# Five attention layers with dense experts, then a capacity-routed mixture of experts

A Trainium2 kernel in raw Bass, and a series of changes to it. Each change is traced through the code, then its result is given.

The first part runs 40 units, five layers of eight batch items, and `schedule()` gives all engines one common list of steps: each step has a slot of `PAIRS * u + n` and a rank inside the slot. Every engine walks that list in its own queue, and counting semaphores wrapped in `Signal` order the engines against each other. Projections go through four rotating PSUM banks; queries and keys are split into high and low parts in `SP` and stacked by DMA into a ring of three `QKS` buffers. Scores are formed once for the row maxima, which VectorE gathers in `MX` and turns into a shift, and again for the exponentials, which are mixed with a ring of three `V` buffers. The second part routes rows to eight experts of fixed capacity and normalises the result.

## The inputs

The reference program's inputs, by name, type and shape:

~~~text
x: float32 [8, 256, 256]
ctx_1024: float32 [8, 256, 256]
fside_BxSxS2_0: float32 [8, 256, 256]
mask_BxS2_bf1: bool [8, 256]
mask_BxSxS2_ik1: int32 [8, 256, 256]
L0_attn_W: float32 [768, 256]
L0_attn_b: float32 [768]
L0_xattn_Wq: float32 [256, 256]
L0_xattn_Wk: float32 [256, 256]
L0_xattn_Wv: float32 [256, 256]
L0_xattn_Wo: float32 [256, 256]
L0_xattn_bo: float32 [256]
L0_xattn_g1: float32 [256]
L0_xattn_b1: float32 [256]
L0_xattn_g2: float32 [256]
L0_xattn_b2: float32 [256]
L0_ffn_n1_w: float32 [256]
L0_ffn_n2_w: float32 [256]
L0_ffn_wq: float32 [256, 256]
L0_ffn_wk: float32 [256, 256]
L0_ffn_wv: float32 [256, 256]
L0_ffn_wo: float32 [256, 256]
L0_ffn_qn_w: float32 [16]
L0_ffn_kn_w: float32 [16]
L0_ffn_gate_w: float32 [4, 256]
L0_ffn_e0_up: float32 [512, 256]
L0_ffn_e0_down: float32 [256, 512]
L0_ffn_e1_w1: float32 [512, 256]
L0_ffn_e1_w2: float32 [512, 256]
L0_ffn_e1_down: float32 [256, 512]
L0_ffn_e2_l1: float32 [512, 256]
L0_ffn_e2_l2: float32 [512, 512]
L0_ffn_e2_l3: float32 [512, 512]
L0_ffn_e2_l4: float32 [256, 512]
L0_ffn_e3_down: float32 [256, 256]
L0_ffn_e3_up: float32 [512, 256]
L0_ffn_e3_out: float32 [256, 512]
L1_attn_ln_w: float32 [256]
L1_attn_ln_b: float32 [256]
L1_attn_Wq: float32 [256, 256]
L1_attn_bq: float32 [256]
L1_attn_Wk: float32 [256, 256]
L1_attn_bk: float32 [256]
L1_attn_Wv: float32 [256, 256]
L1_attn_bv: float32 [256]
L1_attn_Wo: float32 [256, 256]
L1_attn_bo: float32 [256]
L1_xattn_wq_k: float32 [256, 256]
L1_xattn_wq_b: float32 [256]
L1_xattn_wk_k: float32 [256, 256]
L1_xattn_wk_b: float32 [256]
L1_xattn_wv_k: float32 [256, 256]
L1_xattn_wv_b: float32 [256]
L1_xattn_wo_k: float32 [256, 256]
L1_xattn_wo_b: float32 [256]
L1_ffn_wg: float32 [256, 8]
L1_ffn_w1: float32 [8, 256, 1024]
L1_ffn_b1: float32 [8, 1024]
L1_ffn_w2: float32 [8, 1024, 256]
L1_ffn_b2: float32 [8, 256]
~~~

## The kernel

This version passes the check below. Parts that the changes do not touch are left out, as marked.

~~~python
from contextlib import ExitStack
import numpy as np
import concourse.bass as bass
from concourse import mybir
F32 = mybir.dt.float32
F32R = mybir.dt.float32r
BF16 = mybir.dt.bfloat16
I32 = mybir.dt.int32
U32 = mybir.dt.uint32
U8 = mybir.dt.uint8
ALU = mybir.AluOpType
ACT = mybir.ActivationFunctionType
AX = mybir.AxisListType
P = 128
B, S, C = 8, 256, 256
H, D = 16, 16
CC = C // P
TT = S // P
PAIRS = H // 2
LAYERS = 5
UNITS = LAYERS * B
RING = 3
MSLOTS, ESLOTS, BANKS = 1, 1, 4
EXPERT_TILES = 8
VSTEP = 17
VROWS = 16 * VSTEP + 16
FFN, CTX = 2, 3
HID = 512
E1, DFF, CAP = 8, 1024, int(1.25 * B * S / 8)
KEEP = 192
SKIP = C - KEEP
Q_PARTS = (0, 0, 1)
K_PARTS = (0, 1, 0)
ROWS = D * len(Q_PARTS)
SHIFT = 2
HALF = P // 2
LOW = -1.0e30
CAUSAL = (0, 2)
class Signal:
    def __init__(self, name, sem, known, step=1):
        self.name, self.sem, self.known, self.step, self.count = name, sem, known, step, 0
    def __call__(self, *label):
        key = self.name, self.known["part"], label
        self.count += self.step
        assert self.known["pass"] or not label or key not in self.known, key
        self.known[key] = self.count
        return self.sem, self.step
    def at(self, *label):
        key = self.name, self.known["part"], label
        assert not self.known["pass"] or key in self.known, key
        return self.sem, self.known.get(key, self.step)
def build(nc, t, known):
    known["part"] = "first"
    outer = ExitStack()
    with outer:
        x5_dram = nc.dram_tensor("x5_rows", [B * S, C], F32, kind="Internal").ap()
        slots_dram = nc.dram_tensor("slot_rows", [E1 * CAP, C], F32, kind="Internal").ap()
        expert_dram = nc.dram_tensor("expert_rows", [E1 * CAP, C], F32, kind="Internal").ap()
        with ExitStack() as ctx:
            attention_layers(nc, outer, ctx, t, known, x5_dram)
        known["part"] = "routed"
        with ExitStack() as ctx:
            routed_mixture(nc, ctx, t, known, x5_dram, slots_dram, expert_dram)
ENDS, EXP, MAX, WEIGHT, OTHER, MIX = range(6)
def schedule():
    slots = {}
    def put(at, rank, *step):
        slots.setdefault(at, []).append((rank, step))
    BEFORE = {
        0: {-13: ["T"], -10: ["q"], -8: ["k"], -6: ["stack"], -4: ["v"]},
        1: {-17: ["context"], -14: ["centre"], -13: ["H"], -12: ["T"], -11: ["TC"], -10: ["q", "mask"], -9: ["xb"],
            -8: ["k"], -6: ["mask row", "stack"], -4: ["v"]},
        2: {-20: ["H"], -19: ["T"], -16: ["q"], -14: ["k"], -13: ["sums"], -11: ["spread"], -9: ["split"],
            -6: ["stack"], -4: ["v"]},
        3: {-20: ["H"], -19: ["T"], -16: ["q"], -14: ["k"], -12: ["swap"], -10: ["xb"], -9: ["split"],
            -6: ["stack"], -4: ["v"]},
        4: {-15: ["masks"], -14: ["keys"], -13: ["T"], -10: ["q"], -9: ["xb"], -8: ["k"],
            -6: ["stack"], -5: ["turn masks"], -3: ["v"], 5: ["group"]},
    }
    AFTER = {8: ["parts", "shift"], 21: ["y0", "y1"], 23: ["yT"], 26: ["w"], 27: ["norm"]}
    EXPERT = {27: ["scaled"], 28: ["Tf", "gate"], 29: ["route", "e0"], 30: ["e2a", "down0"], 31: ["e3a", "e2b"],
              32: ["e3b"], 33: ["e2c"], 34: ["down3", "e1a"], 35: ["e1b", "down2"], 36: ["down1"], 37: ["normf"]}
    LAST = {l: {"q": -9, "k": -7, "v": -3, "w": 27} for l in range(LAYERS)}
    LAST[2].update(q=-15, k=-13)
    LAST[3].update(q=-15, k=-13)
    for u in range(UNITS):
        l, b = divmod(u, B)
        at = lambda n: PAIRS * u + n
        for where in (BEFORE[l], AFTER):
            for n, steps in where.items():
                for step in steps:
                    if not (l == 2 and step == "norm"):
                        put(at(n), ENDS if step == "parts" else OTHER, step, u, 0)
        if l == 2:
            for n, steps in EXPERT.items():
                for step in steps:
                    put(at(n), OTHER, step, u, 0)
        if l == 4:
            put(at(28), OTHER, "out", u, 0)
        for p in range(PAIRS):
            put(at(p), MAX, "max", u, p)
            put(at(11 + p), EXP, "exp", u, p)
            if l == 4:
                put(at(11 + p), WEIGHT, "weight", u, p)
                put(at(13 + p), MIX, "mix", u, p)
            elif p % 2 == 1:
                put(at(12 + p), MIX, "mix", u, p)
        if b == B - 1 and l + 1 < LAYERS:
            for kind, n in LAST[l].items():
                if (l, kind) != (0, "w"):
                    put(at(n), OTHER, "reload", u, kind)
        if u < B - 1:
            put(at(-10), OTHER, "x", u + 1, 0)
        if 2 <= u < 2 + EXPERT_TILES:
            put(at(3), OTHER, "expert weights", u, u - 2)
    order = []
    for at in sorted(slots):
        order += [step for _, step in sorted(slots[at], key=lambda x: x[0])]
    return order
def attention_layers(nc, outer, ctx, t, known, x5_dram):
    def sb(name, shape, dt=F32):
        return ctx.enter_context(nc.sbuf_tensor(name, shape, dt))
    def semaphore(name):
        return outer.enter_context(nc.semaphore(name))
    def signal(name, step=1):
        return Signal(name, semaphore(name), known, step)
# ... lines 127 to 142 left out
    WEIGHT_OF = {kind: sb(f"weight_{kind}", [P, CC, C]) for kind in "qkvw"}
# ... lines 144 to 152 left out
    X = [sb(f"xb{b}", [P, TT, C]) for b in range(B)]
    HN = sb("h", [P, TT, C])
    HT = [sb(f"hT{k}", [P, CC, S]) for k in range(2)]
    HTF = sb("hTf", [P, CC, S])
    KT = [up1b[:, k, :].rearrange("p (c s) -> p c s", c=CC) for k in range(2)]
    QK = sb("qk", [P, 2, CC, S])
    CB = QK[:, 0, :, :]
    MASKS = [QK[:, n, :, :].bitcast(I32) for n in range(2)]
    TMP = sb("tmp", [P, 2, CC, S])
    SP = sb("split", [P, 4, CC * S], F32R)
    QKS = [sb(f"stack{k}", [P, PAIRS, 2, S], F32R) for k in range(RING)]
    V = [sb(f"v{k}", [P, TT, VROWS]) for k in range(RING)]
    PR = sb("probs", [P, 5, 2, TT, S])
    HID_A, HID_B = [sb(f"hidden{k}", [P, 4, S]) for k in range(2)]
    HID_C = PR[:, 4, :, :, :].rearrange("p a b c -> p (a b) c")
    O = sb("o", [P, 4, S])
    Y = sb("y", [P, TT, C])
    YT = sb("yT", [P, CC, S])
    T = [sb(f"t{k}", [P, TT, C]) for k in range(2)]
    NQ = [l2[:, k, 0:S].bitcast(BF16).rearrange("p (a s) -> p a s", a=TT) for k in range(RING)]
    NK = [l2[:, k, S:2 * S].bitcast(BF16).rearrange("p (a s) -> p a s", a=TT) for k in range(RING)]
    GP = [l3[:, k, :].rearrange("p (a s) -> p a s", a=TT) for k in range(2)]
    mr_u8 = sb("mr_u8", [1, S], U8)
    m_row = sb("m_row", [1, S], F32R)
    ST = [sb(f"ast{k}", [P, TT, 6]) for k in range(4)]
    MV = [sb(f"amv{k}", [P, TT, 2]) for k in range(4)]
    VE = [sb(f"ave{k}", [P, 3, TT]) for k in range(4)]
    RSTD = [sb(f"arstd{k}", [P, 3, TT]) for k in range(4)]
    RATIO = sb("ratio", [P, B, 2, TT])
    MX = sb("mx", [P, TT, 2, PAIRS])
    MB = sb("max_parts", [P, TT, 2, SHIFT, PAIRS])
    MT = sb("mT", [SHIFT * H, S], F32R)
    RS = sb("rs", [P, TT, H])
    NT = TMP[0:2 * H, 0, 0, :]
    GT = sb("gt", [P, 10, TT, 4])
    GM = sb("gmx", [P, 6, TT])
    MSLOT = [ctx.enter_context(nc.psum_tensor(f"mslot{i}", [P, 2, TT, S], F32)) for i in range(MSLOTS)]
    ESLOT = [ctx.enter_context(nc.psum_tensor(f"eslot{i}", [P, 2, TT, S], F32)) for i in range(ESLOTS)]
    BANK = [ctx.enter_context(nc.psum_tensor(f"bank{i}", [P, 2, S], F32)) for i in range(BANKS)]
# ... lines 192 to 215 left out
    consts_in = semaphore("consts_in")
    experts_in = semaphore("experts_in")
    COL = {n: i for i, n in enumerate(
        ["g1", "b1", "g2", "b2", "n1", "n2", "lw", "lb", "bqA", "bkA", "bqD", "bkD", "bqE", "bkE", "qn"])}
    GAIN = {1: ("g1", "b1"), 2: ("n1", None), 3: ("lw", "lb"), "f": ("n2", None)}
    QB = {0: "bqA", 3: "bqD", 4: "bqE"}
    KB = {0: "bkA", 3: "bkD", 4: "bkE"}
    def col(name, c=0):
        i = 2 * COL[name] + c
        return cols[:, i:i + 1]
    VROW = {0: 0, 3: 2, 4: 4}
    OROW = {1: 1, 3: 3, 4: 5}
    PROJ = {"q": lambda l: 3 * l, "k": lambda l: 3 * l + 1, "v": lambda l: 3 * l + 2, "w": lambda l: 14 + l}
# ... lines 229 to 235 left out
    def shift_rows(l):
        first = ROWS + (1 if l == 1 else 0)
        return first, first + SHIFT
    CONSTS = [(ident, "ident"), (rope_swap, "rope_swap"), (head_sum, "head_sum"), (head_spread, "head_spread"), (rope_cos, "rope_cos"),
              (rope_sin, "rope_sin"), (cols, "cols"), (gate, "gate"), (prefer, "prefer")]
    EXPERTS = [(up0, "up0"), (l1, "l1"), (l2, "l2"), (downs, "downs"), (down3, "down3"), (l3, "l3"), (up3, "up3"),
               (up1a, "up1a"), (up1b, "up1b")]
    with nc.Block() as block:
        @block.sync
        def _(sp):
            sp.dma_start(Y[:, 0, 0:P], t["causal_q"]).then_inc(consts_in, 16)
            sp.dma_start(Y[:, 1, 0:P], t["causal_k"]).then_inc(consts_in, 16)
            for dst, name in CONSTS:
                sp.dma_start(dst.ap(), t[name]).then_inc(consts_in, 16)
            sp.wait_ge(consts_in, 16 * (len(CONSTS) + 2))
        @block.gpsimd
        def _(pool):
            pool.memset(powers[:, 0:2, :], -0.5)
            pool.memset(powers[:, 2, :], 0.5)
            pool.memset(eps_col[:, :], eps_f)
            pool.memset(sum_cols[:, 0:D], 0.0)
            pool.memset(sum_cols[:, D:32], 1.0)
            for k in range(RING):
                pool.memset(V[k][:, :, :], 1.0)
        @block.vector
        def _(dve):
            for k in range(RING):
                dve.memset(QKS[k][:, :, 0, :].bitcast(F32), 1.0)
                for a in range(2):
                    dve.memset(QKS[k][HALF * a + 32:HALF * a + HALF, :, 1, :].bitcast(F32), 1.0)
            dve.wait_ge(consts_in, 16 * (len(CONSTS) + 2))
            dve.tensor_copy(ident_b[:, :], ident[:, :])
            dve.tensor_copy(causal_q[:, :], Y[:, 0, 0:P])
            dve.tensor_copy(causal_k[:, :], Y[:, 1, 0:P])
    block = ctx.enter_context(nc.Block())
    ORDER = schedule()
    def bank_of(*label):
        return BANK[known.get(("bank", label), 0)]
    def mixing(u, p):
        if layer(u) == 4 and p % 2 == 0:
            return mixed.at(u, p)
        return bank_filled.at("o", u, p // 2)
    def shift_transfer(u, a):
        first, end = shift_rows(layer(u))
        return (QKS[u % RING][HALF * a + first:HALF * a + end, :, 0, :].bitcast(F32),
                MT[a * SHIFT * PAIRS:(a + 1) * SHIFT * PAIRS, :].bitcast(F32))
    def weighted_free(u, p):
        if p >= 2:
            return mixing(u, p - 2)
        return mixing(u - 1, PAIRS - 2 + p) if layer(u - 1) == 4 else mixing(u - 1, PAIRS - 1)
    READER = {"T": act_read, "TC": act_read, "neg": act_read, "sums": act_read, "q2": dve_read, "k2": dve_read, "o": act_read,
# ... lines 287 to 289 left out
    def reader(label):
        kind, u = label[:2]
        if kind == "v":
            return dve_read if layer(u) in VROW else act_read
        if kind in ("q", "k"):
            return act_read if layer(u) in (2, 3) else dve_read
        return READER[kind]
    def last_stack(u):
        return [stack_in[u % RING][c].at(u) for c in range(CC)]
    @block.tensor
    def _(pe):
        last_in_bank = [None] * BANKS
        turn_of = {"bank": 0}
        def bank(*label):
            at = turn_of["bank"] % BANKS
            turn_of["bank"] += 1
            if last_in_bank[at] is not None:
                pe.wait_ge(*reader(last_in_bank[at]).at(*last_in_bank[at]))
            last_in_bank[at] = label
            known["bank", label] = at
            return BANK[at]
        def transposes(label, src):
            ps = bank(*label)
            for c in range(CC):
                for tt in range(TT):
                    mm = pe.transpose(ps[:, c, tt * P:(tt + 1) * P], src[:, tt, c * P:(c + 1) * P], ident[:, :])
            mm.then_inc(*bank_filled(*label))
        def turn(u):
            l, b = divmod(u, B)
            if l == 0:
                pe.wait_ge(*x_in[b].at())
                transposes(("T", u), X[b])
            elif l == 4:
                pe.wait_ge(*pool_step.at("x", u - B))
                transposes(("T", u), X[b])
            else:
                pe.wait_ge(*pool_step.at("h", u))
                transposes(("T", u), HN)
        def source(u):
            l = layer(u)
            if l == 1:
                pe.wait_ge(*act_read.at("TC", u))
                return KT[u % 2]
            if l == 4:
# ... lines 334 to 336 left out
        def project(kind, u, src):
            pe.wait_ge(*weight_in[kind].at(layer(u)))
            ps = bank(kind, u)
            for co in range(CC):
                for ci in range(CC):
                    mm = pe.matmul(ps[:, co, :], WEIGHT_OF[kind][:, ci, co * P:(co + 1) * P], src[:, ci, :],
                                   start=ci == 0, stop=ci == CC - 1)
            mm.then_inc(*bank_filled(kind, u))
        def project_rows(kind, u, src):
            pe.wait_ge(*weight_in[kind].at(layer(u)))
            ps = bank(kind, u)
            for tt in range(TT):
                for ci in range(CC):
                    mm = pe.matmul(ps[:, tt, :], src[:, ci, tt * P:(tt + 1) * P], WEIGHT_OF[kind][:, ci, :],
                                   start=ci == 0, stop=ci == CC - 1)
            mm.then_inc(*bank_filled(kind, u))
        def rotary_partners(u):
            for n, kind in enumerate(("q", "k")):
                pe.wait_ge(*act_read.at(kind, u))
                ps = bank(kind + "2", u)
                pe.matmul(ps[:, :, :], rope_swap[:, :], QK[:, n, :, :], start=True, stop=True)\
                    .then_inc(*bank_filled(kind + "2", u))
        def head_sums(u):
            ps = bank("sums", u)
            pe.wait_ge(*act_step.at("sqk", u))
            for n in range(2):
                for c in range(CC):
                    mm = pe.matmul(ps[0:2 * H, 0, :], head_sum[:, n * CC + c, :], TMP[:, n, c, :],
                                   start=n + c == 0, stop=n * CC + c == 2 * CC - 1)
            mm.then_inc(*bank_filled("sums", u))
        def spread_inverses(u):
            pe.wait_ge(*dve_step.at("inverse", u))
            for n, kind in enumerate(("q", "k")):
                ps = bank(kind + "2", u)
                for c in range(CC):
                    mm = pe.matmul(ps[:, c, :], head_spread[:, n * CC + c, :], NT, start=True, stop=True)
                mm.then_inc(*bank_filled(kind + "2", u))
        def scores_for_max(u, p):
            l = layer(u)
            if p == 0:
                for c in range(CC):
                    pe.wait_ge(*stack_in[u % RING][c].at(u))
                if l == 4:
                    pe.wait_ge(*pool_step.at("nk", u))
            n = PAIRS * u + p
            if n >= MSLOTS:
# ... lines 383 to 401 left out
        def turn_maxima(u):
            ps = bank("neg", u)
            pe.wait_ge(*dve_step.at("parts", u))
            for qt in range(TT):
                mm = pe.transpose(ps[0:SHIFT * H, 0, qt * P:(qt + 1) * P],
                                  MB[:, qt, :, :, :].rearrange("p a b c -> p (a b c)"), ident[:, :])
            mm.then_inc(*bank_filled("neg", u))
# ... lines 409 to 446 left out
        def mix_weighted(u, p):
# ... lines 448 to 454 left out
            for kt in range(TT):
                for a, r in enumerate(rows_of):
                    pe.matmul(ps[r:r + 32, 0, :], sum_cols[:, :], PR[:, p % 3, a, kt, :], start=kt == 0, stop=False)
            pe.wait_ge(*dve_step.at("weighted", u, p))
            pe.wait_ge(*pool_step.at("weighted", u, p))
            for kt in range(TT):
                for a, r in enumerate(rows_of):
# ... lines 462 to 483 left out
        def expert_down(u, e, src):
            ps = bank("down", u, e)
            for tt in range(TT):
                for k in range(4):
                    mm = pe.matmul(ps[:, tt, 0:KEEP], src[:, k, tt * P:(tt + 1) * P], downs[:, e, k, :],
                                   start=k == 0, stop=k == 3)
            mm.then_inc(*bank_filled("down", u, e))
        for step, u, n in ORDER:
# ... lines 492 to 494 left out
            elif step == "TC":
                pe.wait_ge(*dve_step.at("hc", u))
                transposes(("TC", u), CB)
            elif step == "q":
# ... lines 499 to 527 left out
            elif step == "w" and l > 0:
                pe.wait_ge(*act_read.at("yT", u))
                project_rows("w", u, YT)
            elif step == "Tf":
                pe.wait_ge(*dve_step.at("hf", u))
                transposes(("Tf", u), Y)
            elif step == "gate":
                pe.wait_ge(experts_in, 16 * len(EXPERTS))
                pe.wait_ge(*act_read.at("Tf", u))
                ps = bank("gate", u)
# ... lines 538 to 574 left out
    def _(act):
        def read_turned(kind, u, dst, names):
            act.wait_ge(*bank_filled.at(kind, u))
            ps = bank_of(kind, u)
            if names is None:
                act.activation(dst[:, :, :], ps[:, :, :], ACT.Copy).then_inc(*act_read(kind, u))
                return
            gain, bias = names
            for c in range(CC):
                a = act.activation(dst[:, c, :], ps[:, c, :], ACT.Identity, scale=col(gain, c),
                                   bias=col(bias, c) if bias else 0.0)
            a.then_inc(*act_read(kind, u))
        def read_projected(kind, u):
            n, l = "qk".index(kind), layer(u)
            act.wait_ge(*bank_filled.at(kind, u))
            ps = bank_of(kind, u)
            bias = (QB, KB)[n].get(l)
            if l in (2, 3) and u > 2 * B:
                act.wait_ge(*dve_step.at("split", u - 1))
            if l == 2:
                act.activation(TMP[:, n, :, :], ps[:, :, :], ACT.Square).then_inc(*act_step("sq" + kind, u))
                act.activation(QK[:, n, :, :], ps[:, :, :], ACT.Identity, scale=col("qn", n))\
                   .then_inc(*act_read(kind, u))
                return
            if l == 3:
                for c in range(CC):
                    a = act.activation(QK[:, n, c, :], ps[:, c, :], ACT.Identity, bias=col(bias, c))
                a.then_inc(*act_read(kind, u))
                return
            if u >= 1:
                for c in range(CC):
                    act.wait_ge(*stack_in[(u - 1) % RING][c].at(u - 1))
            high = SP[:, 2 * n, :].rearrange("p (c t) -> p c t", c=CC)
            if bias is None:
                a = act.activation(high, ps[:, :, :], ACT.Copy)
            else:
                for c in range(CC):
                    a = act.activation(high[:, c, :], ps[:, c, :], ACT.Identity, bias=col(bias, c))
# ... lines 613 to 629 left out
        def hidden(kind, u, dst, func, through, halves=2):
            if through is not None:
                act.wait_ge(*through)
            for part in range(halves):
                act.wait_ge(*bank_filled.at(kind, u, part))
                act.activation(dst[:, 2 * part:2 * part + 2, :], bank_of(kind, u, part)[:, :, :], func)\
                   .then_inc(*act_read(kind, u, part))
        free = {k: None for k in range(4)}
        for step, u, n in ORDER:
# ... lines 639 to 674 left out
            elif step == "route":
                act.wait_ge(*dve_step.at("gate_sub", u))
                act.activation(GT[:, 1, :, :], GT[:, 0, :, :], ACT.Exp).then_inc(*act_step("gate_exp", u))
            elif step == "e0":
# ... lines 679 to 692 left out
    def _(dve):
        def then(ins):
            ins.then_inc(*dve_chain())
            dve.wait_ge(dve_chain.sem, dve_chain.count)
        def statistics(k, src, label, mean_square):
# ... lines 698 to 702 left out
            if mean_square:
                then(a)
                then(dve.tensor_tensor(VE[k][:, 0, :], MV[k][:, :, 0], MV[k][:, :, 0], ALU.mult))
                a = dve.tensor_tensor(MV[k][:, :, 1], VE[k][:, 0, :], MV[k][:, :, 1], ALU.add)
            a.then_inc(*dve_step("stat", *label))
        def low_part(kind, u):
            n, l = "qk".index(kind), layer(u)
# ... lines 710 to 721 left out
        def read_values(u):
# ... lines 723 to 726 left out
            if l == 4 and u < 4 * B + RING:
                dve.wait_ge(*pool_step.at("v_zeros", u))
            for tt in range(TT):
                a = dve.tensor_tensor(heads_of(u, tt)[:, :, 0:D], ps[:, tt, :].rearrange("p (h d) -> p h d", d=D),
                                      rows[:, 0, :].rearrange("p (h d) -> p h d", d=D), ALU.add)
            a.then_inc(*dve_read("v", u))
        def partners(u):
            for n, kind in enumerate(("q", "k")):
                dve.wait_ge(*bank_filled.at(kind + "2", u))
                sin = rope_sin[:, :].unsqueeze(1).to_broadcast([P, CC, S])
                dve.tensor_tensor(TMP[:, n, :, :], bank_of(kind + "2", u)[:, :, :], sin, ALU.mult)\
                   .then_inc(*dve_read(kind + "2", u))
        def normalise_heads(u):
            for n, kind in enumerate(("q", "k")):
                dve.wait_ge(*bank_filled.at(kind + "2", u))
                dve.wait_ge(*act_read.at(kind, u))
                dve.tensor_tensor(QK[:, n, :, :], QK[:, n, :, :], bank_of(kind + "2", u)[:, :, :], ALU.mult)\
                   .then_inc(*dve_read(kind + "2", u))
        def split(u):
            l = layer(u)
            full = [QK[:, n, :, :].rearrange("p a b -> p (a b)") for n in range(2)]
            for c in range(CC):
                dve.wait_ge(*stack_in[(u - 1) % RING][c].at(u - 1))
            for n, kind in enumerate("qk"):
                dve.wait_ge(*dve_read.at(kind + "2", u))
                if l == 3:
                    dve.wait_ge(*pool_step.at("cos" + kind, u))
                    then(dve.tensor_tensor(QK[:, n, :, :], QK[:, n, :, :], TMP[:, n, :, :], ALU.add))
                dve.tensor_copy(SP[:, 2 * n, :], full[n]).then_inc(*dve_step("high " + kind, u))
            for n, kind in enumerate("qk"):
                dve.wait_ge(*dve_step.at("high " + kind, u))
                a = dve.tensor_tensor(SP[:, 2 * n + 1, :], full[n], SP[:, 2 * n, :], ALU.subtract)
            a.then_inc(*dve_step("split", u))
        def maximum(u, p):
            l = layer(u)
            if p == 0 and u >= 1:
                dve.wait_ge(*dve_step.at("parts", u - 1))
            dve.wait_ge(*max_filled.at(u, p))
            ps = MSLOT[(PAIRS * u + p) % MSLOTS]
            for qt in range(TT):
                if l in CAUSAL:
                    a = dve.tensor_reduce(MX[:, qt, :, p], ps[:, :, qt, 0:(qt + 1) * P], AX.X, ALU.max)
            if l not in CAUSAL:
                a = dve.tensor_reduce(MX[:, :, :, p].rearrange("p q a -> p a q"), ps[:, :, :, :], AX.X, ALU.max)
            a.then_inc(*maxed(u, p))
        def maxima_parts(u):
            m = MX[:, :, :, :].rearrange("p q a h -> p (q a) h")
            high, low = [MB[:, :, :, j, :].rearrange("p q a h -> p (q a) h") for j in range(2)]
            dve.wait_ge(*maxed.at(u, PAIRS - 1))
            then(dve.tensor_scalar(high.bitcast(F32R), m, -1.0, None, ALU.mult))
            dve.scalar_tensor_tensor(out=low.bitcast(F32R), in0=m, scalar=-1.0, in1=high, op0=ALU.mult, op1=ALU.subtract)\
               .then_inc(*dve_step("parts", u))
        def outputs(u, qt):
            dve.wait_ge(*bank_filled.at("y", u, qt))
            ps = bank_of("y", u, qt)[:, :, :].rearrange("p a (b e) -> p (a b) e", e=32)
            then(dve.reciprocal(RS[:, qt, :].unsqueeze(2), ps[:, :, D:D + 1]))
            dst = Y[:, qt, :].rearrange("p (h d) -> p h d", d=D)
            dve.tensor_tensor(dst, ps[:, :, 0:D], RS[:, qt, :].unsqueeze(2).to_broadcast([P, H, D]), ALU.mult)\
               .then_inc(*dve_read("y", u, qt))
        def residual(u):
            l, b = divmod(u, B)
            t_, x_ = T[u % 2][:, :, :], X[b][:, :, :]
            if u >= 2:
                dve.wait_ge(*pool_step.at("x", u - 2))
            if l == 0:
                dve.wait_ge(*dve_read.at("y", u, TT - 1))
# ... lines 793 to 800 left out
            else:
                dve.wait_ge(*pool_step.at("xb", u))
                dve.tensor_tensor(t_, ps[:, :, :], x_, ALU.add).then_inc(*dve_read("w", u))
            dve.wait_ge(*dve_read.at("w", u))
# ... lines 805 to 830 left out
        def read_gate(u):
# ... lines 832 to 836 left out
            dve.tensor_tensor(GT[:, 0, :, :], GT[:, 2, :, :],
                              GM[:, 0, :].unsqueeze(2).to_broadcast([P, TT, 4]), ALU.subtract)\
               .then_inc(*dve_step("gate_sub", u))
        def add_expert(u, e):
            dve.wait_ge(*bank_filled.at("down", u, e))
# ... lines 842 to 848 left out
        for step, u, n in ORDER:
            l, b = divmod(u, B)
            if step == "centre":
                dve.wait_ge(*ctx_in.at(u))
                statistics(CTX, CB, ("c", u), False)
                dve.wait_ge(*pool_step.at("rstd", "c", u))
                for tt in range(TT):
                    a = dve.tensor_scalar(CB[:, tt, :], CB[:, tt, :], MV[CTX][:, tt, 0:1], RSTD[CTX][:, 0, tt:tt + 1],
                                          ALU.subtract, ALU.mult)
                a.then_inc(*dve_step("hc", u))
            elif step in ("q", "k") and l in (0, 1, 4):
                low_part(step, u)
            elif step == "v" and l in VROW:
                read_values(u)
            elif step == "sums":
                dve.wait_ge(*act_read.at("sums", u))
                dve.reciprocal(NT, NT).then_inc(*dve_step("inverse", u))
            elif step == "spread":
                normalise_heads(u)
# ... lines 868 to 875 left out
            elif step == "weight":
# ... lines 877 to 879 left out
                dve.tensor_tensor(PR[:, 3 + n % 2, 0, :, :], PR[:, n % 3, 0, :, :], GP[u % 2], ALU.mult)\
                   .then_inc(*dve_step("weighted", u, n))
            elif step == "y0":
                outputs(u, 0)
# ... lines 884 to 888 left out
            elif step == "scaled":
                dve.wait_ge(*pool_step.at("rstd", u))
                for tt in range(TT):
                    a = dve.tensor_scalar(Y[:, tt, :], T[u % 2][:, tt, :], RSTD[u % 2][:, 0, tt:tt + 1], None, ALU.mult)
                a.then_inc(*dve_step("hf", u))
                dve.wait_ge(*dve_step.at("hf", u))
                then(dve.tensor_tensor(T[u % 2][:, :, :], T[u % 2][:, :, :], X[b][:, :, :], ALU.add))
            elif step == "gate":
# ... lines 897 to 911 left out
    def _(pool):
        def then(ins):
            ins.then_inc(*pool_chain())
            pool.wait_ge(pool_chain.sem, pool_chain.count)
        def inverse_roots(k, label, eps, again=None):
            pool.wait_ge(*dve_step.at("stat", *label))
            a = pool.tensor_scalar(VE[k][:, 0, :], MV[k][:, :, 1], eps, None, ALU.add)
            n = 1
            if again is not None:
                pool.tensor_scalar(VE[k][:, 1, :], MV[k][:, :, 1], 1.0 + again, eps * again, ALU.mult, ALU.add)
                a = pool.tensor_scalar(VE[k][:, 2, :], MV[k][:, :, 1], eps, None, ALU.add)
                n = 3
            then(a)
            pool.tensor_tensor(RSTD[k][:, 0:n, :], VE[k][:, 0:n, :], powers[:, 0:n, :], ALU.pow)\
                .then_inc(*pool_step("rstd", *label))
        def centred(k, u, label, again):
            b = u % B
            pool.wait_ge(*pool_step.at("rstd", *label))
            if again:
                pool.tensor_copy(RATIO[:, b, :, :], RSTD[k][:, 1:3, :])
            for tt in range(TT):
                a = pool.tensor_scalar(X[b][:, tt, :], T[u % 2][:, tt, :], MV[k][:, tt, 0:1], RSTD[k][:, 0, tt:tt + 1],
                                       ALU.subtract, ALU.mult)
            a.then_inc(*pool_step("x", u))
        for step, u, n in ORDER:
            l, b = divmod(u, B)
            if step == "centre":
                inverse_roots(CTX, ("c", u), eps_n)
            elif step == "mask row":
                pool.wait_ge(*m_in.at(u))
                if u > B:
                    for c in range(CC):
                        pool.wait_ge(*stack_in[(u - 1) % RING][c].at(u - 1))
                pool.tensor_scalar(m_row[:, :], mr_u8[:, :], -LOW, LOW, ALU.mult, ALU.add)\
                    .then_inc(*pool_step("m_row", u))
            elif step == "H":
                pool.wait_ge(*pool_step.at("x", u - B))
                if u > B:
                    pool.wait_ge(*bank_filled.at("T", u - 1))
                for tt in range(TT):
                    a = pool.tensor_scalar(HN[:, tt, :], X[b][:, tt, :], RATIO[:, b, 0, tt:tt + 1],
                                           RATIO[:, b, 1, tt:tt + 1], ALU.mult, ALU.mult)
                a.then_inc(*pool_step("h", u))
            elif step == "swap":
                for k, kind in enumerate(("q", "k")):
                    pool.wait_ge(*bank_filled.at(kind + "2", u))
                    qk = QK[:, k, :, :]
                    pool.tensor_tensor(qk, qk, rope_cos[:, :].unsqueeze(1).to_broadcast([P, CC, S]), ALU.mult)\
                        .then_inc(*pool_step("cos" + kind, u))
            elif step == "xb":
                if l == 4:
                    pool.wait_ge(*bank_filled.at("T", u))
                else:
                    pool.wait_ge(*pool_step.at("h", u))
                x_ = X[b][:, :, :]
                if l == 3:
                    then(pool.tensor_tensor(x_, x_, x_, ALU.add))
                pool.wait_ge(*row_in[1].at(l))
                b_ = rows[:, 1, :].unsqueeze(1).to_broadcast([P, TT, C])
                pool.tensor_tensor(x_, x_, b_, ALU.add).then_inc(*pool_step("xb", u))
            elif step == "turn masks":
                pool.wait_ge(*mask_in.at(u, 1))
                for dst, src in ((NQ, MASKS[0]), (NK, MASKS[1])):
                    a = pool.tensor_scalar(dst[u % RING], src, 4.0e9, -4.0e9, ALU.mult, ALU.add)
                a.then_inc(*pool_step("nk", u))
                if u < 4 * B + RING:
                    pool.wait_ge(*bank_filled.at("o", u - RING, PAIRS // 2 - 1))
                    for tt in range(TT):
                        a = pool.memset(heads_of(u, tt)[:, :, D:VSTEP], 0.0)
                    a.then_inc(*pool_step("v_zeros", u))
            elif step == "weight":
                pool.wait_ge(*exped.at(u, n))
                pool.wait_ge(*group_in[u % 2].at(u))
                pool.wait_ge(*weighted_free(u, n))
                pool.tensor_tensor(PR[:, 3 + n % 2, 1, :, :], PR[:, n % 3, 1, :, :], GP[u % 2], ALU.mult)\
                    .then_inc(*pool_step("weighted", u, n))
            elif step == "w":
                if l == 2:
# ... lines 990 to 998 left out
    def _(sp):
        flat = "b p t c -> (b p) t c"
        def stack(u):
            l, k = layer(u), u % RING
            if u >= RING:
                sp.wait_ge(*exp_filled.at(u - RING, PAIRS - 1))
            for j, (a, b) in enumerate(zip(Q_PARTS, K_PARTS)):
                if j == 0 and l in (2, 3):
                    sp.wait_ge(*dve_step.at("high q", u))
                    sp.wait_ge(*dve_step.at("high k", u))
                elif j == 0:
                    sp.wait_ge(*act_read.at("q", u))
                    sp.wait_ge(*act_read.at("k", u))
                elif j == 1 and l in (2, 3):
                    sp.wait_ge(*dve_step.at("split", u))
                elif j == 1:
                    sp.wait_ge(*dve_read.at("q", u))
                    sp.wait_ge(*dve_read.at("k", u))
                for c in range(CC):
                    d = sp.dma_start(QKS[k][HALF * c + j:HALF * c + ROWS:len(Q_PARTS), :, :, :].bitcast(F32),
                                     SP[:, a:2 + b + 1:2 + b - a, c * S:(c + 1) * S].bitcast(F32))
                    if j < len(Q_PARTS) - 1:
                        d.then_inc(*stack_in[k][c]())
                    elif l not in (1, 2) or (l == 2 and u >= 2 * B + RING):
                        d.then_inc(*stack_in[k][c](u))
                    else:
                        d.then_inc(*stack_in[k][c]())
            for c in range(CC):
                ones = QKS[k][HALF * (c + 1) - 1:HALF * (c + 1), :, 1, :].bitcast(F32)
                row = slice(HALF * c + ROWS, HALF * c + ROWS + 1)
                if l == 1:
                    if u < B + RING:
                        sp.dma_start(QKS[k][row, :, 0, :].bitcast(F32), ones).then_inc(*stack_in[k][c]())
                    sp.wait_ge(*pool_step.at("m_row", u))
                    sp.dma_start(QKS[k][row, :, 1, :].bitcast(F32),
                                 m_row[:, :].bitcast(F32).unsqueeze(1).to_broadcast([1, PAIRS, S]))\
                        .then_inc(*stack_in[k][c](u))
                elif l == 2 and u < 2 * B + RING:
                    sp.dma_start(QKS[k][row, :, 1, :].bitcast(F32), ones).then_inc(*stack_in[k][c](u))
        def reload_row(k, l):
            sp.dma_start(rows[:, k, :], t["rows"][:, (VROW, OROW)[k][l], :]).then_inc(*row_in[k](l))
        def reload(kind, l):
            sp.dma_start(WEIGHT_OF[kind][:, :, :], t["proj"][:, PROJ[kind](l), :, :]).then_inc(*weight_in[kind](l))
        sp.dma_start(X[0][:, :, :], t["x"][0:1].rearrange(flat)).then_inc(*x_in[0]())
        for kind in "qkv":
            reload(kind, 0)
        reload("w", 1)
        reload_row(0, 0)
        reload_row(1, 1)
        for step, u, n in ORDER:
            l, b = divmod(u, B)
            if step == "x":
                sp.dma_start(X[u][:, :, :], t["x"][u:u + 1].rearrange(flat)).then_inc(*x_in[u]())
            elif step == "context":
                if u > B:
                    sp.wait_ge(*bank_filled.at("TC", u - 1))
                sp.dma_start(CB, t["ctx"][b:b + 1].rearrange(flat)).then_inc(*ctx_in(u))
            elif step == "mask":
                if u > B:
                    sp.wait_ge(*pool_step.at("m_row", u - 1))
                sp.dma_start(mr_u8[:, :], t["m_rows"][b:b + 1].rearrange("b o t -> (b o) t")).then_inc(*m_in(u))
            elif step == "masks":
                if u == 4 * B:
                    sp.wait_ge(*dve_step.at("split", u - 1))
                else:
                    sp.wait_ge(*pool_step.at("nk", u - 1))
                sp.dma_start(MASKS[0], t["mask"][b:b + 1].rearrange(flat)).then_inc(*mask_in(u, 0))
                sp.dma_start(MASKS[1], t["maskT"][b:b + 1].rearrange(flat)).then_inc(*mask_in(u, 1))
            elif step == "keys":
                if u >= 4 * B + 2:
                    sp.wait_ge(*bank_filled.at("v", u - 2))
                else:
                    sp.wait_ge(*bank_filled.at("e1b", 3 * B - 1, 1))
                sp.dma_start(KT[u % 2], t["ctxT"][b:b + 1].rearrange(flat)).then_inc(*keys_in[u % 2](u))
            elif step == "group":
                if u >= 4 * B + 2:
                    sp.wait_ge(*dve_step.at("weighted", u - 2, PAIRS - 1))
                    sp.wait_ge(*pool_step.at("weighted", u - 2, PAIRS - 1))
                sp.dma_start(GP[u % 2], t["gpT"][b:b + 1].rearrange(flat)).then_inc(*group_in[u % 2](u))
            elif step == "stack":
# ... lines 1079 to 1088 left out
            elif step == "xb" and b == B - 1 and l in (1, 3):
                sp.wait_ge(*pool_step.at("xb", u))
                reload_row(1, {1: 3, 3: 4}[l])
            elif step == "expert weights":
# ... lines 1093 to 1095 left out
            elif step == "out":
                sp.wait_ge(*pool_step.at("x", u))
                rows_out = x5_dram.rearrange("(b t p) c -> b p t c", t=TT, p=P)[b:b + 1]
                sp.dma_start(rows_out.rearrange(flat), X[b][:, :, :]).then_inc(*x_out(u))
# ... lines 1100 to 1104 left out
def routed_mixture(nc, ctx, t, known, x5_dram, slots_dram, expert_dram):
    def sb(name, shape, dt=F32):
        return ctx.enter_context(nc.sbuf_tensor(name, shape, dt))
    def signal(name, step=1):
        return Signal(name, ctx.enter_context(nc.semaphore(name)), known, step)
    G = B * S // P
    SLOTS = E1 * CAP
    ST = SLOTS // P
    CH = [(0, P), (P, P), (2 * P, CAP - 2 * P)]
    FC = DFF // P
# ... lines 1115 to 1150 left out
    BANK = [ctx.enter_context(nc.psum_tensor(f"pbank{i}", [P, 512], F32)) for i in range(8)]
# ... lines 1152 to 1182 left out
    UPS = [BANK[k] for k in range(2, 5)]
    DOWNS = [BANK[k] for k in range(5, 8)]
# ... lines 1185 to 1191 left out
        def weights(e):
            for name, dst in (("w1", w1), ("w2", w2)):
                if e >= 1:
                    sp.wait_ge(*dve_low.at(name, e - 1))
                sp.dma_start(dst[:, :, :], t[name][e]).then_inc(*w_in[name](e))
# ... lines 1197 to 1214 left out
    TURN = [BANK[k] for k in (0, 1, 5, 6)]
    def logits(pe, n):
        pe.wait_ge(*turned_by(n).at(n))
        for k in range(2):
            g = 2 * n + k
            for ci in range(CC):
                mm = pe.matmul(BANK[2][:, g * E1:(g + 1) * E1], xt[:, n % 4, ci, k * P:(k + 1) * P], wg[:, ci, :],
                               start=ci == 0, stop=ci == CC - 1)
        mm.then_inc(*pe_logits(n))
    def turned_by(n):
        return (act_turned, dve_turned)[n % 2]
# ... lines 1226 to 1255 left out
        def products(out, left, right, start, stop):
            pe.matmul(out, left[0], right[1], start=start, stop=False)
            pe.matmul(out, left[1], right[0], start=False, stop=False)
            return pe.matmul(out, left[0], right[0], start=False, stop=stop)
# ... lines 1260 to 1289 left out
    def _(act):
# ... lines 1291 to 1298 left out
        def weights_high(name, e):
            high, full = {"w1": (w1_high, w1), "w2": (w2_high, w2)}[name]
            act.wait_ge(*w_in[name].at(e))
            if e >= 1:
                act.wait_ge(*(pe_up.at(e - 1, FC - 1) if name == "w1" else pe_down.at(e - 1, 2)))
            act.activation(high[:, :, :], full[:, :, :], ACT.Copy).then_inc(*act_high(name, e))
        weights_high("w1", 0)
# ... lines 1306 to 1325 left out
    def _(dve):
        def then(ins):
            ins.then_inc(*dve_chain())
            dve.wait_ge(dve_chain.sem, dve_chain.count)
        def wide(k):
            return red[:, k, :].unsqueeze(2).to_broadcast([P, G, E1])
        L = lambda k: lg[:, k, :, :]
        R = lambda k: red[:, k, :]
# ... lines 1334 to 1376 left out
        def weights_low(name, e):
            low, high, full = {"w1": (w1_low, w1_high, w1), "w2": (w2_low, w2_high, w2)}[name]
            dve.wait_ge(*act_high.at(name, e))
            dve.tensor_tensor(low[:, :, :], full[:, :, :], high[:, :, :], ALU.subtract).then_inc(*dve_low(name, e))
# ... lines 1381 to 1402 left out
        def normalised(k):
            dve.wait_ge(*pool_done.at("rstd", k))
            for g in range(4 * k, 4 * k + 4):
                a = dve.tensor_scalar(back[:, g, :], x5[:, g, :], mv[:, g, 0:1], rstd[:, g:g + 1], ALU.subtract,
                                      ALU.mult)
            a.then_inc(*dve_out(k))
# ... lines 1409 to 1513 left out
def program(nc, arrays, known):
    t = {}
    for name, v in arrays.items():
        t[name] = nc.dram_tensor(f"in_{name}", v.shape, mybir.dt.from_np(v.dtype), kind="ExternalInput").ap()
    t["out"] = nc.dram_tensor("out_x", [B * S, C], F32, kind="ExternalOutput").ap()
    for name in ("x", "ctx", "ctxT"):
        t[name] = t[name].rearrange("b (t p) c -> b p t c", p=P)
    build(nc, t, known)
    return nc
# ... lines 1523 to 1533 left out
~~~

## The check

Each version is built for the chip and then run in the instruction-level simulator with its race detector on. The run must end, and the outputs must be finite and agree with the reference within bounds. A version can fail by a data race (a PSUM bank conflict among them), a semaphore race, a deadlock, NaN or inf, wrong values, a read of memory that it has not written, or a refusal by the build. The simulator fills memory that was never written with NaN and refuses most reads of bytes that still belong to an earlier tile.

## Change 1, to the kernel above

~~~diff
--- before.py
+++ after.py
@@ -759,8 +759,6 @@
             a.then_inc(*dve_step("split", u))
         def maximum(u, p):
             l = layer(u)
-            if p == 0 and u >= 1:
-                dve.wait_ge(*dve_step.at("parts", u - 1))
             dve.wait_ge(*max_filled.at(u, p))
             ps = MSLOT[(PAIRS * u + p) % MSLOTS]
             for qt in range(TT):
~~~

The change deletes the DVE wait on `dve_step.at("parts", u - 1)` that opened `maximum(u, 0)`. Two things are to be checked: whether every read of `MX` by `maxima_parts(u - 1)` has finished before the first `tensor_reduce` of unit `u` writes `MX`, and whether `max_filled.at(u, 0)` can be reached only after the tensor queue has waited for `parts` of unit `u - 1`.

`MX` is a single buffer without a unit index. `maxima_parts(u - 1)` reads all of it twice: the `tensor_scalar` is closed by `then`, but the `scalar_tensor_tensor` with `in0=m` only raises `dve_step("parts", u)` and the DVE moves on. Take unit 1. `"parts"` of unit 0 is in slot 8 with rank `ENDS` = 0 and `max` of (1, 0) is in slot 8 with rank `MAX` = 2, so the `tensor_reduce` into `MX[:, qt, :, p]` follows that read. The VectorE page of the Trainium skill calls the flush between two DVE instructions a start-to-start gap, not a fence. A semaphore must order them.

The wait left is `max_filled.at(u, p)`. On the tensor queue the wait for `parts` is in `turn_maxima`, which makes the `SHIFT * H` rows that `shift_transfer` moves; it is the tensor work of `"shift"`. That step has rank `OTHER` = 4 in slot 8, behind `max` of (1, 0). So `max_filled` for (1, 0) can be raised with `parts` of unit 0 outstanding, and the write to `MX` is unordered against the read.

Verdict: it fails with a data race.

Result: the version failed with a data race.

~~~text
RaceCondition: Single-core race (core 0)
WRITE(mx) without proper synchronization with prior op READ(mx) which is DVE instruction #44, but this WRITE is only synchronized with DVE instructions through #43.
Prior Instruction I-12832 : DVE TensorScalarPtr wait:S[dve_chain]>=1 out=[dt.float32r@max_parts_set+8:[[64, 128], [16, 4], [1, 8]]] in=[dt.float32@mx_set:[[32, 128], [1, 32]], -1, dt.float32@max_parts_set:[[64, 128], [16, 4], [1, 8]]] op0=AluOpType.mult reverse0=False op1=AluOpType.subtract reverse1=False apply_transpose=False is_tensor_scalar_addr=False is_scalar_tensor_tensor=True is_tensor_tensor_scan=False negate_second_output=False  update:S[dve_step]++1
[cut]
~~~

## Change 2, to the kernel above

~~~diff
--- before.py
+++ after.py
@@ -61,7 +61,7 @@
         known["part"] = "routed"
         with ExitStack() as ctx:
             routed_mixture(nc, ctx, t, known, x5_dram, slots_dram, expert_dram)
-ENDS, EXP, MAX, WEIGHT, OTHER, MIX = range(6)
+OTHER, MIX, MAX, EXP, WEIGHT = range(5)
 def schedule():
     slots = {}
     def put(at, rank, *step):
@@ -90,7 +90,7 @@
             for n, steps in where.items():
                 for step in steps:
                     if not (l == 2 and step == "norm"):
-                        put(at(n), ENDS if step == "parts" else OTHER, step, u, 0)
+                        put(at(n), OTHER, step, u, 0)
         if l == 2:
             for n, steps in EXPERT.items():
                 for step in steps:
@@ -589,8 +589,6 @@
             act.wait_ge(*bank_filled.at(kind, u))
             ps = bank_of(kind, u)
             bias = (QB, KB)[n].get(l)
-            if l in (2, 3) and u > 2 * B:
-                act.wait_ge(*dve_step.at("split", u - 1))
             if l == 2:
                 act.activation(TMP[:, n, :, :], ps[:, :, :], ACT.Square).then_inc(*act_step("sq" + kind, u))
                 act.activation(QK[:, n, :, :], ps[:, :, :], ACT.Identity, scale=col("qn", n))\
@@ -937,7 +935,6 @@
             l, b = divmod(u, B)
             if step == "centre":
                 inverse_roots(CTX, ("c", u), eps_n)
-            elif step == "mask row":
                 pool.wait_ge(*m_in.at(u))
                 if u > B:
                     for c in range(CC):
@@ -1015,7 +1012,7 @@
                     sp.wait_ge(*dve_read.at("q", u))
                     sp.wait_ge(*dve_read.at("k", u))
                 for c in range(CC):
-                    d = sp.dma_start(QKS[k][HALF * c + j:HALF * c + ROWS:len(Q_PARTS), :, :, :].bitcast(F32),
+                    d = sp.dma_start(QKS[k][HALF * c + D * j:HALF * c + D * (j + 1), :, :, :].bitcast(F32),
                                      SP[:, a:2 + b + 1:2 + b - a, c * S:(c + 1) * S].bitcast(F32))
                     if j < len(Q_PARTS) - 1:
                         d.then_inc(*stack_in[k][c]())
@@ -1052,10 +1049,8 @@
             elif step == "context":
                 if u > B:
                     sp.wait_ge(*bank_filled.at("TC", u - 1))
+                    sp.wait_ge(*pool_step.at("m_row", u - 1))
                 sp.dma_start(CB, t["ctx"][b:b + 1].rearrange(flat)).then_inc(*ctx_in(u))
-            elif step == "mask":
-                if u > B:
-                    sp.wait_ge(*pool_step.at("m_row", u - 1))
                 sp.dma_start(mr_u8[:, :], t["m_rows"][b:b + 1].rearrange("b o t -> (b o) t")).then_inc(*m_in(u))
             elif step == "masks":
                 if u == 4 * B:
~~~

The change reorders ranks in `schedule`, drops the `split` wait in `read_projected`, folds the mask steps into `centre` and `context`, and stacks contiguous row blocks. Two things are to be checked: whether `split(u - 1)` has finished with `QK` before `read_projected` overwrites it for unit `u`, and whether the `m_row`, `m_in` and `stack_in` waits can all be met in their new queue positions.

`split(u - 1)` stands in slot 8u - 17 and `"q"` of unit u in slot 8u - 16. Offset 8 puts `"parts"` and `"shift"` of unit u - 3 in slot 8u - 16 too, both `OTHER`; units are appended in ascending order and the sort is stable, so both precede `"q"`. There `turn_maxima(u - 3)` waits for `parts`, which the DVE raises after `split(u - 1)`. The Trainium skill's PSUM page states that VectorE's queue is strict FIFO. Both raise the counting `dve_step`, so `bank_filled` for `q` already covers the split. `OTHER` = 0 also keeps `"parts"` ahead of `MAX` = 2, as `maximum` needs.

`"context"` in slot 8u - 17 waits for `m_row` of u - 1, raised in slot 8u - 22 after the stack of u - 2, also slot 8u - 22. `"centre"` in slot 8u - 14 raises `rstd` first, then needs `m_in` (8u - 17) and the stack of u - 1 (8u - 14). That stack needs `exp_filled` of (u - 4, 7), slot 8u - 14, and nothing later, so no circle forms.

The blocks `D * j` to `D * (j + 1)` fill the same 48 rows, identically for queries and keys, so each contraction keeps its terms.

Verdict: it passes the check.

Result: the version passed the check.

## Change 3, on top of change 2

~~~diff
--- before.py
+++ after.py
@@ -67,17 +67,17 @@
     def put(at, rank, *step):
         slots.setdefault(at, []).append((rank, step))
     BEFORE = {
-        0: {-13: ["T"], -10: ["q"], -8: ["k"], -6: ["stack"], -4: ["v"]},
-        1: {-17: ["context"], -14: ["centre"], -13: ["H"], -12: ["T"], -11: ["TC"], -10: ["q", "mask"], -9: ["xb"],
-            -8: ["k"], -6: ["mask row", "stack"], -4: ["v"]},
+        0: {-13: ["T"], -10: ["q"], -8: ["k"], -5: ["stack"], -4: ["v"]},
+        1: {-17: ["context"], -14: ["centre"], -13: ["H"], -12: ["T"], -11: ["TC"], -10: ["q"], -9: ["xb"],
+            -8: ["k"], -5: ["stack"], -4: ["v"]},
         2: {-20: ["H"], -19: ["T"], -16: ["q"], -14: ["k"], -13: ["sums"], -11: ["spread"], -9: ["split"],
-            -6: ["stack"], -4: ["v"]},
+            -5: ["stack"], -4: ["v"]},
         3: {-20: ["H"], -19: ["T"], -16: ["q"], -14: ["k"], -12: ["swap"], -10: ["xb"], -9: ["split"],
-            -6: ["stack"], -4: ["v"]},
+            -5: ["stack"], -4: ["v"]},
         4: {-15: ["masks"], -14: ["keys"], -13: ["T"], -10: ["q"], -9: ["xb"], -8: ["k"],
-            -6: ["stack"], -5: ["turn masks"], -3: ["v"], 5: ["group"]},
+            -5: ["stack", "turn masks"], -4: ["v"], 5: ["group"]},
     }
-    AFTER = {8: ["parts", "shift"], 21: ["y0", "y1"], 23: ["yT"], 26: ["w"], 27: ["norm"]}
+    AFTER = {8: ["parts"], 9: ["shift"], 21: ["y0", "y1"], 23: ["yT"], 26: ["w"], 27: ["norm"]}
     EXPERT = {27: ["scaled"], 28: ["Tf", "gate"], 29: ["route", "e0"], 30: ["e2a", "down0"], 31: ["e3a", "e2b"],
               32: ["e3b"], 33: ["e2c"], 34: ["down3", "e1a"], 35: ["e1b", "down2"], 36: ["down1"], 37: ["normf"]}
     LAST = {l: {"q": -9, "k": -7, "v": -3, "w": 27} for l in range(LAYERS)}
@@ -589,6 +589,8 @@
             act.wait_ge(*bank_filled.at(kind, u))
             ps = bank_of(kind, u)
             bias = (QB, KB)[n].get(l)
+            if l in (2, 3) and u > 2 * B:
+                act.wait_ge(*dve_step.at("split", u - 1))
             if l == 2:
                 act.activation(TMP[:, n, :, :], ps[:, :, :], ACT.Square).then_inc(*act_step("sq" + kind, u))
                 act.activation(QK[:, n, :, :], ps[:, :, :], ACT.Identity, scale=col("qn", n))\
~~~

The change moves `stack` to -5, layer 4's `v` to -4 and `shift` to 9, and adds a `split` wait to `read_projected`. Two things are to be checked: whether `read_projected` writes `QK` for unit `u` only after `split(u - 1)` has read it, and whether layer 4's `read_values(u)` writes `V[u % RING]` only after the mixes of unit `u - RING` have read it.

`QK` is read by `split(u - 1)`, whose last subtraction raises `dve_step("split", u)`. In layers 2 and 3 `read_projected` now waits for `split` of u - 1 before either write to `QK`, for units 17 to 31. Unit 16 follows layer 1, where `split` is not scheduled. `split(u - 1)` is in slot 8u - 17 and `"q"` in 8u - 16, so the wait can be met. This place holds.

`V[u % RING]` of unit 35 is `V[2]`, last used by unit 32, also layer 4. There `mix` of (32, 7) is at offset 13 + 7: slot 256 + 20 = 276. `"v"` of unit 35 is now in slot 280 - 4 = 276 as well, and `OTHER` = 0 sorts before `MIX` = 1. The tensor queue therefore projects `v` of 35 before the matmuls of `mix` (32, 7) that read `V[2]`. The Trainium skill's TensorE page states that matmuls complete in program order, so a filled `v` bank says nothing about those later ones. The `v_zeros` wait applies only to `u < 4 * B + RING`, that is below 35. `read_values(35)` overwrites `V[2]` under the reads of its last mix: a data race.

Verdict: it fails with a data race.

Result: the version failed with a data race.

~~~text
RaceCondition: Single-core race (core 0)
WRITE(v2) without proper synchronization with prior op READ(v2) which is PE instruction #6467, but this WRITE is only synchronized with PE instructions through #6462.
Prior Instruction I-8535 :  PE Matmult wait:S[pool_step]>=161 out=[dt.float32@bank1_set+32768:[[512, 32], [1, 256]]] in=[dt.float32@probs_set+4096:[[5120, 128], [1, 256]], dt.float32@v2_set+238:[[576, 128], [1, 32]]] start_tensor_calc=False stop_tensor_calc=False tile_size=(128, 32) tile_position=(0, 64) 
Current Instruction I-15510 : DVE TensorTensor wait:S[row_in0]>=48 out=[dt.float32@v2_set:[[576, 128], [17, 16], [1, 16]]] in=[dt.float32@bank2_set:[[512, 128], [1, 256]], dt.float32@rows_set:[[512, 128], [1, 256]]] op=AluOpType.add 
~~~

## Change 4, on top of change 2

~~~diff
--- before.py
+++ after.py
@@ -67,17 +67,17 @@
     def put(at, rank, *step):
         slots.setdefault(at, []).append((rank, step))
     BEFORE = {
-        0: {-13: ["T"], -10: ["q"], -8: ["k"], -6: ["stack"], -4: ["v"]},
-        1: {-17: ["context"], -14: ["centre"], -13: ["H"], -12: ["T"], -11: ["TC"], -10: ["q", "mask"], -9: ["xb"],
-            -8: ["k"], -6: ["mask row", "stack"], -4: ["v"]},
+        0: {-13: ["T"], -10: ["q"], -8: ["k"], -5: ["stack"], -4: ["v"]},
+        1: {-17: ["context"], -14: ["centre"], -13: ["H"], -12: ["T"], -11: ["TC"], -10: ["q"], -9: ["xb"],
+            -8: ["k"], -5: ["stack"], -4: ["v"]},
         2: {-20: ["H"], -19: ["T"], -16: ["q"], -14: ["k"], -13: ["sums"], -11: ["spread"], -9: ["split"],
-            -6: ["stack"], -4: ["v"]},
+            -5: ["stack"], -4: ["v"]},
         3: {-20: ["H"], -19: ["T"], -16: ["q"], -14: ["k"], -12: ["swap"], -10: ["xb"], -9: ["split"],
-            -6: ["stack"], -4: ["v"]},
+            -5: ["stack"], -4: ["v"]},
         4: {-15: ["masks"], -14: ["keys"], -13: ["T"], -10: ["q"], -9: ["xb"], -8: ["k"],
-            -6: ["stack"], -5: ["turn masks"], -3: ["v"], 5: ["group"]},
+            -5: ["stack", "turn masks"], -4: ["v"], 5: ["group"]},
     }
-    AFTER = {8: ["parts", "shift"], 21: ["y0", "y1"], 23: ["yT"], 26: ["w"], 27: ["norm"]}
+    AFTER = {8: ["parts"], 9: ["shift"], 21: ["y0", "y1"], 23: ["yT"], 26: ["w"], 27: ["norm"]}
     EXPERT = {27: ["scaled"], 28: ["Tf", "gate"], 29: ["route", "e0"], 30: ["e2a", "down0"], 31: ["e3a", "e2b"],
               32: ["e3b"], 33: ["e2c"], 34: ["down3", "e1a"], 35: ["e1b", "down2"], 36: ["down1"], 37: ["normf"]}
     LAST = {l: {"q": -9, "k": -7, "v": -3, "w": 27} for l in range(LAYERS)}
~~~

The change moves `stack` to -5, layer 4's `v` to -4 and `shift` one slot after `parts`, leaving every engine's code as it was. Two things are to be checked: whether some remaining wait orders `split(u - 1)` before `read_projected` overwrites `QK` for unit `u`, and whether layer 4's `read_values(u)` writes `V[u % RING]` only after the mixes of unit `u - RING` have read it.

`split(16)` reads `QK[:, 0]` and `QK[:, 1]` in slot 128 - 9 = 119, the subtractions after both copies. `"q"` of unit 17 is in slot 136 - 16 = 120, where ACT's `read_projected` waits for `bank_filled.at(kind, u)` and writes `QK[:, n, :, :]`; the version it starts from has no `split` wait there. The tensor queue's link past that split is `turn_maxima(14)`, which waits for `parts` of unit 14, raised by the DVE in slot 120.

`turn_maxima` makes the `SHIFT * H` rows that `shift_transfer` moves, so it belongs to `"shift"`. That step of unit 14 stood in slot 120 ahead of `"q"`; at offset 9 it is in slot 121, behind it. `project` can now fill the `q` bank while `split(16)` is still held by its `stack_in` wait. ACT overwrites `QK[:, 0]` under the subtraction: a data race. `"k"`, in slot 122, is still covered.

`"v"` of unit 35 and `mix` of (32, 7) share slot 276, `OTHER` before `MIX`, and `v_zeros` covers only units below 35. `V[2]` is a second fault, met far later than slot 120.

Verdict: it fails with a data race.

Result: the version failed with a data race.

~~~text
RaceCondition: Single-core race (core 0)
WRITE(qk) without proper synchronization with prior op READ(qk) which is DVE instruction #453, but this WRITE is only synchronized with DVE instructions through #450.
Prior Instruction I-13564 : DVE TensorTensor wait:S[dve_step]>=44 out=[dt.float32r@split_set+512:[[2048, 128], [1, 512]]] in=[dt.float32@qk_set:[[1024, 128], [1, 512]], dt.float32r@split_set:[[2048, 128], [1, 512]]] op=AluOpType.subtract 
Current Instruction I-11061 : ACT Activation out=[dt.float32@qk_set:[[1024, 128], [1, 512]]] in=[dt.float32@bank2_set:[[512, 128], [1, 512]], 0, dt.float32@cols_set+28:[[32, 128], [1, 1]], 0] func=ActivationFunctionType.Identity  update:S[act_read]++1
~~~
